# Landmark attention, Fourier mixing and Mamba scan layer over sixteen batches

A Trainium2 kernel in raw Bass, and a series of changes to it. Each change is traced through the code, then its result is given.

The kernel runs one hybrid layer over 16 batches: attention with an iterated matrix inverse, a Fourier mixing block, a Mamba selective scan and a second Fourier block. After `attention(0)` and `attend(0)`, each `Fori(1, B)` trip i runs the Mamba front of batch i - 1, the attention of batch i with eight scan units woven between its steps, and then `mamba_out(i - 1)` and the rest of batch i. The sync engine loads `xin` and stores `x4`; the tensor engine writes PSUM tensors `PA` (attention) and `PM` (Mamba), each of four 2 KiB banks, and the scalar, vector and pool engines work on the results. Apart from the one-time set-up, every hand-over between engines is a counted semaphore: a producer raises it a fixed number of times per batch, and a consumer waits for a threshold computed from the batch number.

## The inputs

The reference program's inputs, by name, type and shape:

~~~text
L0_attn_a_x: float32 [16, 256, 128]
L0_attn_a_W_attn: float32 [128, 384]
L0_attn_a_W_proj: float32 [128, 128]
L0_attn_b_W_in: float32 [128, 512]
L0_attn_b_conv_w: float32 [4, 1, 256]
L0_attn_b_conv_b: float32 [256]
L0_attn_b_W_x: float32 [256, 96]
L0_attn_b_W_dt: float32 [64, 256]
L0_attn_b_b_dt: float32 [256]
L0_attn_b_A_log: float32 [256, 16]
L0_attn_b_D: float32 [256]
L0_attn_b_W_out: float32 [256, 128]
L0_ffn_w_freq_real: float32 [128, 128]
L0_ffn_w_freq_imag: float32 [128, 128]
L0_ffn_bias: float32 [128]
~~~

## The kernel

This version passes the check below. Parts that the changes do not touch are left out, as marked.

~~~python
from contextlib import ExitStack
import numpy as np
import concourse.bass as bass
from concourse import mybir
F32 = mybir.dt.float32
BF16 = mybir.dt.bfloat16
ALU = mybir.AluOpType
ACT = mybir.ActivationFunctionType
AX = mybir.AxisListType
P = 128
B, T, C = 16, 256, 128
TT = T // P
NH, HS, NL = 16, 8, 64
NP = NH // 2
POOLED = T // NL
NITER = 6
ZC = NL + HS
VC = HS + 1
DI, DT = 256, 2
NS, RK, KC = 16, 64, 4
NQ = 4
NU = DT * NS // NQ
EPS = 1e-5
LN_MOST = 2.0 ** 62
TAB = {}
# ... lines 26 to 30 left out
TABW = _at
# ... lines 32 to 35 left out
    def put(name, a):
        tab[:, TAB[name][0]:TAB[name][1]] = a
# ... lines 38 to 53 left out
class Link:
    def __init__(self, sem, per_batch):
        self.sem, self.per_batch = sem, per_batch
    def start(self, b):
        self.base, self.n = b * self.per_batch, 0
    def __call__(self, eng, ins):
        self.n += 1
        ins.then_inc(self.sem, 1)
        eng.wait_ge(self.sem, self.base + self.n)
def hybrid_layer_kernel(nc, x, W_attn, W_proj, W_in, conv_w, conv_b, W_x, W_dt, b_dt, A_log, D, W_out,
                        w_re, w_im, bias, tab, pick, out):
    ctx = ExitStack()
    with ctx:
        def sb(name, shape, dt=F32):
            return ctx.enter_context(nc.sbuf_tensor(name, shape, dt))
        def sem(name):
            return ctx.enter_context(nc.semaphore(name))
# ... lines 71 to 91 left out
        bias_b = sb("bias_b", [P, C])
        def const(name):
            return tb[:, TAB[name][0]:TAB[name][1]]
        ident = const("ident")
# ... lines 96 to 109 left out
        EL = sb("EL", [P, 4, TT, 4 * NL])
        ELT = sb("ELT", [P, TT, NP, P])
        nmaxN = sb("nmaxN", [P, NP])
        EN = sb("EN", [P, NP, T])
        ENT = sb("ENT", [P, TT, NP, P])
# ... lines 115 to 142 left out
        u = sb("u", [P, DT, T])
        sres = sb("sres", [P, DT, T])
        dlr = sb("dlr", [RK, T])
        bc = sb("bc", [3 * NS, 2, T])
        bch = sb("bch", [3 * NS, 2, T], BF16)
        bcs = sb("bcs", [3 * NS, 2, T], BF16)
        spa = sb("spa", [P, DT, T])
        spp = sb("spp", [P, DT, T])
        delta = sb("delta", [P, DT, T])
        du = sb("du", [P, DT, T])
        c_sb = sb("c_sb", [P, NS, T])
        dA = sb("dA", [P, 2, NQ, T])
        dBu = sb("dBu", [P, 2, NQ, T])
        hst = sb("hst", [P, 2, NQ, T])
        hc = sb("hc", [P, 2, NQ, T])
        ym = sb("ym", [P, DT, T])
        x3 = sb("x3", [P, TT, C])
        x3b = sb("x3b", [P, TT, C])
        x4 = sb("x4", [P, TT, C])
        PA = ctx.enter_context(nc.psum_tensor("PA", [P, 4, 512], F32))
        PM = ctx.enter_context(nc.psum_tensor("PM", [P, 4, 512], F32))
        names = """weights_in tables_in x_in x_out
            pick_cast convw_ready nconvb_ready wx3_ready negA_ready zeros_ready fT_ps fT_sb ffnM_ps ffnM_sb
            a_var a_rs0 a_xn_ready a_xT_ps a_xT_ready qk_ps qk_ready v_ps v_ready lm_ready
            K_ps K_sub K_exp K_ready L_ps L_sub L_exp LT_ps LT_act LT_dve
# ... lines 168 to 176 left out
        S = {n: sem(n) for n in names}
        NW = 15
# ... lines 179 to 182 left out
        def _(sp):
            def load_x(b):
                sp.dma_start(xin[:, :, :], x[bass.ds(b, 1), :, :].rearrange("b (t p) c -> p (b t) c", p=P)
                             ).then_inc(S["x_in"], 16)
            def store(b):
                sp.wait_ge(S["x4_ready"], b + 1)
                sp.dma_start(out[bass.ds(b, 1), :, :].rearrange("b (t p) c -> p (b t) c", p=P), x4[:, :, :]
                             ).then_inc(S["x_out"], 16)
            sp.dma_start(tb[:, :], tab).then_inc(S["tables_in"], 16)
            load_x(0)
            sp.dma_start(pick_f[:, :], pick).then_inc(S["weights_in"], 16)
            sp.dma_start(wqkv[:, :], W_attn).then_inc(S["weights_in"], 16)
            sp.dma_start(wproj[:, :], W_proj).then_inc(S["weights_in"], 16)
            sp.dma_start(wre[:, :], w_re).then_inc(S["weights_in"], 16)
            sp.dma_start(wim[:, :], w_im).then_inc(S["weights_in"], 16)
            sp.dma_start(win[:, :], W_in).then_inc(S["weights_in"], 16)
            sp.dma_start(convw_b[:, :, :], conv_w.rearrange("k a d -> a k d").broadcast_to([P, KC, DI])
                         ).then_inc(S["weights_in"], 16)
            sp.dma_start(convb[:, :], conv_b.rearrange("(t p) -> p t", p=P),
                         allow_slow_non_contiguous=True).then_inc(S["weights_in"], 16)
            sp.dma_start(wx[:, :, :], W_x.rearrange("(t p) r -> p t r", p=P)).then_inc(S["weights_in"], 16)
            sp.dma_start(wdt[:, :], W_dt).then_inc(S["weights_in"], 16)
            sp.dma_start(bdt[:, :], b_dt.rearrange("(t p) -> p t", p=P),
                         allow_slow_non_contiguous=True).then_inc(S["weights_in"], 16)
            sp.dma_start(negA[:, :, :], A_log.rearrange("(t p) n -> p t n", p=P)).then_inc(S["weights_in"], 16)
            sp.dma_start(dskip[:, :], D.rearrange("(t p) -> p t", p=P),
                         allow_slow_non_contiguous=True).then_inc(S["weights_in"], 16)
            sp.dma_start(wout[:, :, :], W_out.rearrange("(t p) c -> p t c", p=P)).then_inc(S["weights_in"], 16)
            sp.dma_start(bias_b[:, :], bias.rearrange("(a c) -> a c", a=1).broadcast_to([P, C])
                         ).then_inc(S["weights_in"], 16)
            sp.wait_ge(S["x1_ready"], 1)
            load_x(1)
            store(0)
            with sp.Fori(2, B) as i:
                sp.wait_ge(S["x_out"], 16 * (i - 1))
                sp.wait_ge(S["x1_ready"], i)
                load_x(i)
                store(i - 1)
            store(B - 1)
            sp.wait_ge(S["x_out"], 16 * B)
        @block.tensor
        def _(pe):
            pe.wait_ge(S["tables_in"], 16)
            pe.wait_ge(S["weights_in"], 16 * NW)
            pe.matmul(PM[:, 0, 0:P], wre[:, :], const("cos"), start=True, stop=False)
            pe.matmul(PM[:, 0, 0:P], wim[:, :], const("sin"), start=False, stop=True)
            pe.matmul(PM[:, 0, P:2 * P], wim[:, :], const("cos"), start=True, stop=False)
# ... lines 230 to 233 left out
            pe.matmul(PM[:, 1, 0:P], fT[:, 1, :], const("insin"), start=False, stop=True
                      ).then_inc(S["ffnM_ps"], 1)
            def turn(src, bank, done):
                for t in range(TT):
                    mm = pe.transpose(bank[:, t * P:(t + 1) * P], src[:, t, :], ident)
                mm.then_inc(done, 1)
# ... lines 240 to 290 left out
            def inverse_start(b):
                pe.wait_ge(S["Kbd_ready"], b + 1)
                pe.wait_ge(S["NT_act"], b + 1)
                pe.matmul(PA[:, 0, :], const("halfones"), Ks[:, :, :], start=True, stop=True)
# ... lines 295 to 309 left out
            def inverse_step(b, j):
                last = j == NITER - 1
                if j == 0:
                    pe.wait_ge(S["z_ready"], b + 1)
                for e in range(2):
                    pe.wait_ge(S["Ybd_ready"], b * 2 * NITER + 2 * j + e + 1)
                    for p in range(4):
                        q = 4 * e + p
                        mm = pe.matmul(PA[:, e, p * P:p * P + ZC], Ybd[:, q, :], Yz[:, q, :],
                                       start=True, stop=True)
                    mm.then_inc(S["sq_ps"], 1)
                for e in range(2):
                    pe.wait_ge(S["A_bd"], b * 2 * NITER + 2 * j + e + 1)
                    pe.wait_ge(S["M_ready"], b * 2 * NITER + 2 * j + e + 1)
                    c0 = NL if last else 0
                    for p in range(4):
                        q = 4 * e + p
                        mm = pe.matmul(PA[:, 2 + e, p * P + c0:p * P + ZC], Abd[:, q, :], Mr[:, q, c0:ZC],
                                       start=True, stop=True)
                    mm.then_inc(S["cube_ps"], 1)
            def attend(b):
                pe.wait_ge(S["zp_ready"], b + 1)
                for t in range(TT):
                    for p in range(NP):
                        at = (t * NP + p) * 2 * VC
                        mm = pe.matmul(PA[:, 0, at:at + 2 * VC], ELT[:, t, p, :], zp[:, p, :],
                                       start=True, stop=True)
                mm.then_inc(S["y_ps"], 1)
                pe.wait_ge(S["y_ready"], b + 1)
                turn(yat[:, :, :, :].rearrange("p t h d -> p t (h d)"), PA[:, 1, :], S["yT_ps"])
                pe.wait_ge(S["yT_ready"], b + 1)
                for t in range(TT):
                    mm = pe.matmul(PA[:, 2, t * C:(t + 1) * C], yT[:, t * P:(t + 1) * P], wproj[:, :],
                                   start=True, stop=True)
                mm.then_inc(S["proj_ps"], 1)
            def fourier(b, xn, bank_t, xT, bank_y, xn_ready, xT_ps, xT_ready, done):
# ... lines 346 to 351 left out
                mm.then_inc(done, 1)
            def fourier1(b):
                fourier(b, a_xn, PA[:, 0, :], a_xT, PA[:, 1, :],
                        S["f1_xn_ready"], S["f1_xT_ps"], S["f1_xT_ready"], S["f1_ps"])
            def mamba_front(b):
                pe.wait_ge(S["m_xn_ready"], b + 1)
                turn(m_xn, PM[:, 0, :], S["m_xT_ps"])
                pe.wait_ge(S["m_xT_ready"], b + 1)
                for d in range(DT):
                    for k in range(KC):
                        pe.matmul(PM[:, 1, d * T:(d + 1) * T], wconv[:, k, d * P:(d + 1) * P],
                                  xpT[:, k:k + T], start=(k == 0), stop=(k == KC - 1))
                for d in range(DT):
                    mm = pe.matmul(PM[:, 2, d * T:(d + 1) * T], win[:, DI + d * P:DI + (d + 1) * P],
                                   xpT[:, KC - 1:KC - 1 + T], start=True, stop=True)
                mm.then_inc(S["in_ps"], 1)
                pe.wait_ge(S["u_ready"], b + 1)
                for d in range(DT):
                    pe.matmul(PM[0:RK, 0, 0:T], wx[:, d, 0:RK], u[:, d, :], start=(d == 0), stop=(d == DT - 1))
                for s in range(2):
                    for d in range(DT):
                        mm = pe.matmul(PM[0:3 * NS, 3, s * T:(s + 1) * T],
                                       wx3[:, d, s, :, :], u[:, d, :],
                                       start=(d == 0), stop=(d == DT - 1))
                mm.then_inc(S["dbl_ps"], 1)
                pe.wait_ge(S["dlr_ready"], b + 1)
                for d in range(DT):
                    mm = pe.matmul(PM[:, 1, d * T:(d + 1) * T], wdt[:, d * P:(d + 1) * P], dlr[:, :],
                                   start=True, stop=True)
                mm.then_inc(S["dt_ps"], 1)
                pe.wait_ge(S["bc_ready"], b + 1)
                pe.wait_ge(S["delta_ready"], b + 1)
            def spread_bc(b, q):
                if q > 0:
                    pe.wait_ge(S["dBu_ready"], b * NU + DT * q)
                for h in range(NQ // 2):
                    for n in range(2):
                        mm = pe.matmul(PM[:, h, n * T:(n + 1) * T], pick_s[:, NQ * q + 2 * h + n, :],
                                       bcs[:, 0, :], start=True, stop=True)
                mm.then_inc(S["b_ps"], 1)
                for h in range(NQ // 2):
                    if q > 0 or h > 0:
                        pe.wait_ge(S["c_ready"], b * NS // 2 + 2 * q + h)
                    for n in range(2):
                        mm = pe.matmul(PM[:, 2, n * T:(n + 1) * T], pick_s[:, NQ * q + 2 * h + n, :],
                                       bcs[:, 1, :], start=True, stop=True)
                    mm.then_inc(S["c_ps"], 1)
            def sum_states(b, k):
                d = k % DT
                pe.wait_ge(S["hc_ready"], b * NU + k + 1)
                for n in range(NQ):
                    mm = pe.matmul(PM[:, 3, d * T:(d + 1) * T], ident, hc[:, k % 2, n, :],
                                   start=(k == 0 and n == 0), stop=(k >= NU - DT and n == NQ - 1),
                                   skip_group_check=True)
                mm.then_inc(S["y_acc"], 1)
            def mamba_out(b):
                pe.wait_ge(S["ym_ready"], b + 1)
                for t in range(TT):
                    for d in range(DT):
                        mm = pe.matmul(PM[:, 0, t * C:(t + 1) * C], ym[:, d, t * P:(t + 1) * P],
                                       wout[:, d, :], start=(d == 0), stop=(d == DT - 1))
                mm.then_inc(S["out_ps"], 1)
                fourier(b, m_xn, PM[:, 1, :], f_xT, PM[:, 2, :],
                        S["f2_xn_ready"], S["f2_xT_ps"], S["f2_xT_ready"], S["f2_ps"])
            def attention(b, unit):
                front(b)
                scores_L(b)
                unit(0)
                turn_L(b)
                scores_K(b)
                scores_N(b)
                unit(1)
                turn_N(b)
                inverse_start(b)
                for j in range(NITER):
                    inverse_step(b, j)
                    unit(2 + j)
            def mamba_unit(b, k):
                if k % DT == 0:
                    spread_bc(b, k // DT)
                if k > 0:
                    sum_states(b, k - 1)
            pe.wait_ge(S["ffnM_sb"], 1)
            pe.wait_ge(S["pick_cast"], 1)
            pe.wait_ge(S["convw_ready"], 1)
            pe.wait_ge(S["wx3_ready"], 1)
            pe.wait_ge(S["zeros_ready"], 1)
            attention(0, lambda k: None)
            attend(0)
            fourier1(0)
            with pe.Fori(1, B) as i:
                mamba_front(i - 1)
                attention(i, lambda k: mamba_unit(i - 1, k))
                sum_states(i - 1, NU - 1)
                mamba_out(i - 1)
                attend(i)
                fourier1(i)
            mamba_front(B - 1)
            for k in range(NU):
                mamba_unit(B - 1, k)
            sum_states(B - 1, NU - 1)
            mamba_out(B - 1)
        @block.scalar
        def _(act):
            def copy(dst, src, scale=1.0):
                return act.activation(dst, src, ACT.Copy, scale=scale)
            def first_rstd(b, link, mv, rs, var, done):
                act.wait_ge(var, b + 1)
                link(act, act.activation(rs[:, 0, :], mv[:, :, 1], ACT.Ln, bias=const("eps")))
                act.activation(rs[:, 1, :], rs[:, 0, :], ACT.Exp, scale=-0.5).then_inc(done, 1)
            act.wait_ge(S["weights_in"], 16 * NW)
            act.wait_ge(S["tables_in"], 16)
            act.activation(negA[:, :, :], negA[:, :, :], ACT.Exp).then_inc(S["expA"], 1)
# ... lines 465 to 484 left out
            def lifted_L(b):
# ... lines 486 to 488 left out
                act.wait_ge(S["K_sub"], b + 1)
                act.activation(Ks[:, :, :], Ks[:, :, :], ACT.Exp).then_inc(S["K_exp"], 1)
                act.wait_ge(S["N_max"], b + 1)
                for p in range(NP):
                    ins = act.activation(EN[:, p, :], PA[:, p // 2, p % 2 * T:(p % 2 + 1) * T], ACT.Exp,
                                         bias=nmaxN[:, p:p + 1])
                ins.then_inc(S["N_exp"], 1)
            def inverse_start(b):
                act.wait_ge(S["NT_ps"], b * TT + 1)
                copy(ENT[:, 0, :, :], PA[:, 0:2, :].rearrange("p a (q m) -> p (a q) m", m=P)
                     ).then_inc(S["NT_act"], 1)
            def inverse_step(b, j):
                for e in range(2):
                    act.wait_ge(S["M_ready"], b * 2 * NITER + 2 * j + e + 1)
                    for s in range(2):
                        h = slice(s * NL, (s + 1) * NL)
                        ins = copy(Abd[h, 4 * e:4 * e + 4, s * NL:(s + 1) * NL],
                                   PA[h, e, :].rearrange("p (q m) -> p q m", m=P)[:, :, 0:NL], 0.25)
                    ins.then_inc(S["A_bd"], 1)
            def attend(b):
                act.wait_ge(S["yT_ps"], b + 1)
                copy(yT[:, :], PA[:, 1, 0:T]).then_inc(S["yT_ready"], 1)
                first_rstd(b, act_a, a_mv, a_rs, S["f1_var"], S["f1_rs0"])
                act.wait_ge(S["f1_xT_ps"], b + 1)
                copy(a_xT[:, :], PA[:, 0, 0:T]).then_inc(S["f1_xT_ready"], 1)
            def mamba_front(b):
                act_m.start(b)
                first_rstd(b, act_m, m_mv, m_rs, S["m_var"], S["m_rs0"])
                act.wait_ge(S["m_xT_ps"], b + 1)
                copy(xpT[:, KC - 1:KC - 1 + T], PM[:, 0, 0:T]).then_inc(S["m_xT_ready"], 1)
                act.wait_ge(S["in_ps"], b + 1)
                for d in range(DT):
                    act.activation(gate[:, 0, d, :], PM[:, 1, d * T:(d + 1) * T], ACT.Exp,
                                   scale=-1.0, bias=nconvb[:, d:d + 1])
                act.activation(gate[:, 1, :, :], PM[:, 2, :].rearrange("p (d t) -> p d t", t=T), ACT.Exp,
                               scale=-1.0).then_inc(S["gate_exp"], 1)
                act.wait_ge(S["gate_cut"], b + 1)
                link = act_m
                link(act, act.activation(gate[:, :, :, :], gate[:, :, :, :], ACT.Ln, bias=const("one")))
                act.activation(gate[:, :, :, :], gate[:, :, :, :], ACT.Exp, scale=-1.0
                               ).then_inc(S["gate_ready"], 1)
                act.wait_ge(S["dbl_ps"], b + 1)
                copy(dlr[:, :], PM[0:RK, 0, 0:T]).then_inc(S["dlr_ready"], 1)
                copy(bc[:, :, :], PM[0:3 * NS, 3, :].rearrange("p (s t) -> p s t", t=T))
                copy(bch[:, :, :], PM[0:3 * NS, 3, :].rearrange("p (s t) -> p s t", t=T)
                     ).then_inc(S["bc_hi"], 1)
                act.wait_ge(S["dt_ps"], b + 1)
                for d in range(DT):
                    ins = act.activation(spa[:, d, :], PM[:, 1, d * T:(d + 1) * T], ACT.Abs,
                                         bias=bdt[:, d:d + 1])
                ins.then_inc(S["abs_read"], 1)
                act.wait_ge(S["abs_read"], b + 1)
                link(act, act.activation(spa[:, :, :], spa[:, :, :], ACT.Exp, scale=-1.0))
                act.activation(spa[:, :, :], spa[:, :, :], ACT.Ln, bias=const("one")).then_inc(S["sp_ready"], 1)
                act.wait_ge(S["delta_ready"], b + 1)
            def mamba_unit(b, k):
                d, q = k % DT, k // DT
                if k >= 2:
                    act.wait_ge(S["h_ready"], b * NU + k - 1)
                for n in range(NQ):
                    ins = act.activation(dA[:, k % 2, n, 1:T], delta[:, d, 1:T], ACT.Exp,
                                         scale=negA[:, d, NQ * q + n:NQ * q + n + 1])
                ins.then_inc(S["dA_ready"], 1)
                if d == 0:
                    for h in range(NQ // 2):
                        act.wait_ge(S["c_ps"], b * NS // 2 + 2 * q + h + 1)
                        copy(c_sb[:, NQ * q + 2 * h:NQ * q + 2 * h + 2, :],
                             PM[:, 2, :].rearrange("p (n t) -> p n t", t=T)).then_inc(S["c_ready"], 1)
            def mamba_out(b):
                first_rstd(b, act_m, m_mv, m_rs, S["f2_var"], S["f2_rs0"])
                act.wait_ge(S["f2_xT_ps"], b + 1)
                copy(f_xT[:, :], PM[:, 1, 0:T]).then_inc(S["f2_xT_ready"], 1)
            def attention(b, unit):
                front(b)
                unit(0)
                lifted_L(b)
                unit(1)
                inverse_start(b)
                for j in range(NITER):
                    inverse_step(b, j)
                    unit(2 + j)
            attention(0, lambda k: None)
            attend(0)
            with act.Fori(1, B) as i:
                mamba_front(i - 1)
                attention(i, lambda k: mamba_unit(i - 1, k))
                mamba_out(i - 1)
                attend(i)
            mamba_front(B - 1)
            for k in range(NU):
                mamba_unit(B - 1, k)
            mamba_out(B - 1)
        @block.gpsimd
        def _(pool):
            pool.memset(Abd[:, :, :], 0.0)
            pool.memset(zp[:, :, :], 0.0)
            pool.memset(dA[:, :, :, :], 0.0)
            pool.memset(xpT[:, :], 0.0)
            pool.memset(v1[:, :, :, :], 1.0).then_inc(S["filled"], 1)
            pool.wait_ge(S["filled"], 1)
            pool.memset(zp[0:NL, :, HS], 1.0)
            pool.memset(zp[NL:P, :, VC + HS], 1.0).then_inc(S["zeros_ready"], 1)
            def block_diagonal(dst, src):
                n = src.shape[1]
                mask = const("halfones").rearrange("p (s m) -> p s m", m=NL)
                return pool.tensor_tensor(dst.rearrange("p q (s m) -> p q s m", m=NL),
                                          src[:, :, 0:NL].unsqueeze(2).broadcast_to([P, n, 2, NL]),
                                          mask.unsqueeze(1).broadcast_to([P, n, 2, NL]), ALU.mult)
            def inverse_start(b):
                pool.wait_ge(S["K_ready"], b + 1)
                block_diagonal(Kbd[:, :, :], Ks[:, :, :]).then_inc(S["Kbd_ready"], 1)
                pool.wait_ge(S["Y_ready"], b + 1)
                for e in range(2):
                    block_diagonal(Ybd[:, 4 * e:4 * e + 4, :], Yz[:, 4 * e:4 * e + 4, :]
                                   ).then_inc(S["Ybd_ready"], 1)
            def inverse_step(b, j):
                if j < NITER - 1:
                    for e in range(2):
                        pool.wait_ge(S["YZ_ready"], b * 2 * (NITER - 1) + 2 * j + e + 1)
                        block_diagonal(Ybd[:, 4 * e:4 * e + 4, :], Yz[:, 4 * e:4 * e + 4, :]
                                       ).then_inc(S["Ybd_ready"], 1)
            def biased(b, dst, src, ready, done):
                pool.wait_ge(ready, b + 1)
                pool.tensor_tensor(dst[:, :, :], src[:, :, :], bias_b[:, :].unsqueeze(1).broadcast_to([P, TT, C]),
                                   ALU.add).then_inc(done, 1)
            def mamba_front(b):
                pool.wait_ge(S["delta_ready"], b + 1)
                pool.tensor_tensor(du[:, :, :], delta[:, :, :], u[:, :, :], ALU.mult).then_inc(S["du_ready"], 1)
            def mamba_unit(b, k):
                d, q = k % DT, k // DT
                pool.wait_ge(S["h_ready"], b * NU + k + 1)
                pool.wait_ge(S["c_ready"], b * NS // 2 + 2 * q + 2)
                if k >= 2:
                    pool.wait_ge(S["y_acc"], b * NU + k - 1)
                pool.tensor_tensor(hc[:, k % 2, :, :], hst[:, k % 2, :, :], c_sb[:, NQ * q:NQ * (q + 1), :],
                                   ALU.mult).then_inc(S["hc_ready"], 1)
            def attention(b, unit):
                unit(0)
                unit(1)
                inverse_start(b)
                for j in range(NITER):
                    inverse_step(b, j)
                    unit(2 + j)
            pool.wait_ge(S["weights_in"], 16 * NW)
            pool.wait_ge(S["tables_in"], 16)
            attention(0, lambda k: None)
            biased(0, x1b, x1, S["x1_ready"], S["x1b_ready"])
            with pool.Fori(1, B) as i:
                mamba_front(i - 1)
                attention(i, lambda k: mamba_unit(i - 1, k))
                biased(i - 1, x3b, x3, S["x3_ready"], S["x3b_ready"])
                biased(i, x1b, x1, S["x1_ready"], S["x1b_ready"])
            mamba_front(B - 1)
            for k in range(NU):
                mamba_unit(B - 1, k)
            biased(B - 1, x3b, x3, S["x3_ready"], S["x3b_ready"])
        @block.vector
        def _(dve):
            dve.wait_ge(S["weights_in"], 16 * NW)
            dve.wait_ge(S["tables_in"], 16)
            dve.tensor_tensor(wconv[:, :, :], convw_b[:, :, :],
                              win[:, 0:DI].unsqueeze(1).broadcast_to([P, KC, DI]), ALU.mult
                              ).then_inc(S["convw_ready"], 1)
            for s in range(2):
                for r in range(3):
                    ins = dve.tensor_copy(wx3[:, :, s, r, :], wx[:, :, RK + s * NS:RK + (s + 1) * NS])
            ins.then_inc(S["wx3_ready"], 1)
            dve.tensor_scalar(nconvb[:, :], convb[:, :], -1.0, None, ALU.mult).then_inc(S["nconvb_ready"], 1)
            def statistics(b, link, src, st, mv, done):
                for t in range(TT):
                    ins = dve.bn_stats(st[:, t, :], src[:, t, :])
                link(dve, ins)
                dve.memset(pause[:, :], 0.0)
                for t in range(TT):
                    ins = dve.bn_aggr(mv[:, t, :], st[:, t, :])
                ins.then_inc(done, 1)
            def normalise(b, link, src, mv, rs, rs0, dst, done):
                dve.wait_ge(rs0, b + 1)
                link(dve, dve.tensor_tensor(rs[:, 2, :], rs[:, 1, :], rs[:, 1, :], ALU.mult))
                link(dve, dve.scalar_tensor_tensor(out=rs[:, 3, :], in0=mv[:, :, 1], scalar=EPS,
                                                   in1=rs[:, 2, :], op0=ALU.add, op1=ALU.mult))
                link(dve, dve.tensor_scalar(rs[:, 2, :], rs[:, 3, :], -0.5, 1.5, ALU.mult, ALU.add))
                link(dve, dve.tensor_tensor(rs[:, 3, :], rs[:, 2, :], rs[:, 1, :], ALU.mult))
                for t in range(TT):
                    ins = dve.tensor_scalar(dst[:, t, :], src[:, t, :], mv[:, t, 0:1], rs[:, 3, t:t + 1],
                                            ALU.subtract, ALU.mult)
                ins.then_inc(done, 1)
            def spread(ap, n):
                return ap.unsqueeze(2).broadcast_to([ap.shape[0], ap.shape[1], n])
            def front(b):
# ... lines 679 to 693 left out
                dve.tensor_tensor(kz[:, :, :], lm[:, 1, :].unsqueeze(1).broadcast_to([P, 4, NL]),
                                  spread(const("headmask"), NL), ALU.mult).then_inc(S["lm_ready"], 1)
                dve.wait_ge(S["L_ps"], b + 1)
                flat = PA[:, :, :].rearrange("p a (j m) -> p (a j) m", m=NL)
# ... lines 698 to 700 left out
            def softmax_K(b):
# ... lines 702 to 708 left out
                dve.tensor_tensor(Ks[:, :, :].rearrange("p (g j) m -> p g j m", j=2), sc,
                                  nmaxK[:, :].rearrange("p (g j) -> p g j", j=2).unsqueeze(3)
                                  .broadcast_to([P, 4, 2, NL]), ALU.add).then_inc(S["K_sub"], 1)
                dve.wait_ge(S["N_ps"], b + 1)
                dve.tensor_reduce(nmaxN[:, :], PA[:, :, :].rearrange("p g (j t) -> p (g j) t", t=T),
# ... lines 714 to 719 left out
            def inverse_start(b):
# ... lines 721 to 727 left out
                dve.tensor_tensor(Yz[:, :, 0:NL], PA[:, 1, :].rearrange("p (q m) -> p q m", m=NL),
                                  spread(rden[:, :], NL), ALU.mult).then_inc(S["Y_ready"], 1)
                dve.wait_ge(S["nv_ps"], b + 1)
                nv = PA[:, 2, 0:NP * 2 * VC].rearrange("p (q c) -> p q c", c=2 * VC)
# ... lines 732 to 734 left out
                for s in range(2):
                    ins = dve.tensor_tensor(wv[s * NL:(s + 1) * NL, :, :],
                                            nv[s * NL:(s + 1) * NL, :, s * VC:s * VC + HS],
                                            spread(rsumN[s * NL:(s + 1) * NL, :], HS), ALU.mult)
                ins.then_inc(S["w_ready"], 1)
                dve.wait_ge(S["z0_ps"], b + 1)
                dve.tensor_tensor(Yz[:, :, NL:ZC], PA[:, 3, 0:NP * HS].rearrange("p (q c) -> p q c", c=HS),
                                  spread(rden[:, :], HS), ALU.mult).then_inc(S["z_ready"], 1)
                dve.wait_ge(S["z_ready"], b + 1)
            def inverse_step(b, j):
                last = j == NITER - 1
                c0 = NL if last else 0
                for e in range(2):
                    dve.wait_ge(S["sq_ps"], b * 2 * NITER + 2 * j + e + 1)
                    q = slice(4 * e, 4 * e + 4)
                    au = PA[:, e, :].rearrange("p (q m) -> p q m", m=P)[:, :, c0:ZC]
                    dve.scalar_tensor_tensor(out=Hz[:, q, c0:ZC], in0=au, scalar=-15.0 / 13.0,
                                             in1=Yz[:, q, c0:ZC], op0=ALU.mult, op1=ALU.add)
                    dve.scalar_tensor_tensor(out=Mr[:, q, c0:ZC], in0=Yz[:, q, c0:ZC], scalar=-7.0,
                                             in1=au, op0=ALU.mult, op1=ALU.add
                                             ).then_inc(S["M_ready"], 1)
                for e in range(2):
                    dve.wait_ge(S["cube_ps"], b * 2 * NITER + 2 * j + e + 1)
                    q = slice(4 * e, 4 * e + 4)
                    cu = PA[:, 2 + e, :].rearrange("p (q m) -> p q m", m=P)
                    if last:
                        for s in range(2):
                            h = slice(s * NL, (s + 1) * NL)
                            ins = dve.scalar_tensor_tensor(out=zp[h, q, s * VC:s * VC + HS],
                                                           in0=Hz[h, q, NL:ZC], scalar=3.25,
                                                           in1=cu[h, :, NL:ZC], op0=ALU.mult, op1=ALU.subtract)
                        if e == 1:
                            ins.then_inc(S["zp_ready"], 1)
                    else:
                        dve.scalar_tensor_tensor(out=Yz[:, q, :], in0=Hz[:, q, :], scalar=3.25,
                                                 in1=cu[:, :, 0:ZC], op0=ALU.mult, op1=ALU.subtract
                                                 ).then_inc(S["YZ_ready"], 1)
            def attend(b):
                dve.wait_ge(S["y_ps"], b + 1)
                yp = PA[:, 0, 0:TT * NH * VC].rearrange("p (t c) -> p t c", c=VC)
                dve_a(dve, dve.reciprocal(rsumL[:, :], yp[:, :, HS]))
                dve.tensor_tensor(yat[:, :, :, :].rearrange("p t h d -> p (t h) d"), yp[:, :, 0:HS],
                                  spread(rsumL[:, :], HS), ALU.mult).then_inc(S["y_ready"], 1)
                dve.wait_ge(S["proj_ps"], b + 1)
                dve.tensor_tensor(x1[:, :, :], xin[:, :, :], PA[:, 2, 0:T].rearrange("p (t c) -> p t c", c=C),
                                  ALU.add).then_inc(S["x1_ready"], 1)
                dve.wait_ge(S["x1_ready"], b + 1)
                statistics(b, dve_a, x1, a_st, a_mv, S["f1_var"])
                normalise(b, dve_a, x1, a_mv, a_rs, S["f1_rs0"], a_xn, S["f1_xn_ready"])
                dve.wait_ge(S["f1_ps"], b + 1)
                dve.wait_ge(S["x1b_ready"], b + 1)
                dve.tensor_tensor(x2[:, :, :], x1b[:, :, :], PA[:, 1, 0:T].rearrange("p (t c) -> p t c", c=C),
                                  ALU.add).then_inc(S["x2_ready"], 1)
            def mamba_front(b):
                dve_m.start(b)
                dve.wait_ge(S["x2_ready"], b + 1)
                statistics(b, dve_m, x2, m_st, m_mv, S["m_var"])
                normalise(b, dve_m, x2, m_mv, m_rs, S["m_rs0"], m_xn, S["m_xn_ready"])
                dve.wait_ge(S["gate_exp"], b + 1)
                dve.tensor_scalar(gate[:, :, :, :], gate[:, :, :, :], LN_MOST, None, ALU.min
                                  ).then_inc(S["gate_cut"], 1)
                dve.wait_ge(S["gate_ready"], b + 1)
                for d in range(DT):
                    ins = dve.scalar_tensor_tensor(out=u[:, d, :], in0=PM[:, 1, d * T:(d + 1) * T],
                                                   scalar=convb[:, d:d + 1], in1=gate[:, 0, d, :],
                                                   op0=ALU.add, op1=ALU.mult)
                ins.then_inc(S["u_ready"], 1)
                dve.tensor_tensor(sres[:, :, :], PM[:, 2, :].rearrange("p (d t) -> p d t", t=T),
                                  gate[:, 1, :, :], ALU.mult)
                dve.wait_ge(S["bc_hi"], b + 1)
                dve_m(dve, dve.scalar_tensor_tensor(out=bc[:, :, :], in0=bch[:, :, :],
                                                    scalar=const("part1")[0:3 * NS, :], in1=bc[:, :, :],
                                                    op0=ALU.mult, op1=ALU.add))
                dve_m(dve, dve.tensor_copy(bch[:, :, :], bc[:, :, :]))
                dve.scalar_tensor_tensor(out=bcs[:, :, :], in0=bch[:, :, :],
                                         scalar=const("part2")[0:3 * NS, :], in1=bc[:, :, :],
                                         op0=ALU.mult, op1=ALU.add).then_inc(S["bc_ready"], 1)
                dve.wait_ge(S["abs_read"], b + 1)
                for d in range(DT):
                    ins = dve.tensor_scalar(spp[:, d, :], PM[:, 1, d * T:(d + 1) * T], bdt[:, d:d + 1], 0.0,
                                            ALU.add, ALU.max)
                dve_m(dve, ins)
                dve.wait_ge(S["sp_ready"], b + 1)
                dve.tensor_tensor(delta[:, :, :], spp[:, :, :], spa[:, :, :], ALU.add
                                  ).then_inc(S["delta_ready"], 1)
                dve.wait_ge(S["du_ready"], b + 1)
            def mamba_unit(b, k):
                d, q = k % DT, k // DT
                if d == 0:
                    dve.wait_ge(S["b_ps"], b * NS // NQ + q + 1)
                if k >= 2:
                    dve.wait_ge(S["h_ready"], b * NU + k - 1)
                dve.tensor_tensor(dBu[:, k % 2, :, :], PM[:, 0:2, :].rearrange("p a (n t) -> p (a n) t", t=T),
                                  du[:, d, :].unsqueeze(1).broadcast_to([P, NQ, T]), ALU.mult
                                  ).then_inc(S["dBu_ready"], 1)
                dve.wait_ge(S["dBu_ready"], b * NU + k + 1)
                dve.wait_ge(S["dA_ready"], b * NU + k + 1)
                if k >= 2:
                    dve.wait_ge(S["hc_ready"], b * NU + k - 1)
                dve.tensor_tensor_scan(hst[:, k % 2, :, :].rearrange("p n t -> p (n t)"),
                                       dA[:, k % 2, :, :].rearrange("p n t -> p (n t)"),
                                       dBu[:, k % 2, :, :].rearrange("p n t -> p (n t)"),
                                       0.0, ALU.mult, ALU.add).then_inc(S["h_ready"], 1)
            def mamba_out(b):
                dve.wait_ge(S["y_acc"], b * NU + NU)
                for d in range(DT):
                    ins = dve.scalar_tensor_tensor(out=ym[:, d, :], in0=u[:, d, :], scalar=dskip[:, d:d + 1],
                                                   in1=PM[:, 3, d * T:(d + 1) * T], op0=ALU.mult, op1=ALU.add)
                dve_m(dve, ins)
                dve.tensor_tensor(ym[:, :, :], ym[:, :, :], sres[:, :, :], ALU.mult).then_inc(S["ym_ready"], 1)
                dve.wait_ge(S["out_ps"], b + 1)
                dve.tensor_tensor(x3[:, :, :], x2[:, :, :], PM[:, 0, 0:T].rearrange("p (t c) -> p t c", c=C),
                                  ALU.add).then_inc(S["x3_ready"], 1)
                dve.wait_ge(S["x3_ready"], b + 1)
                statistics(b, dve_m, x3, m_st, m_mv, S["f2_var"])
                normalise(b, dve_m, x3, m_mv, m_rs, S["f2_rs0"], m_xn, S["f2_xn_ready"])
                dve.wait_ge(S["f2_ps"], b + 1)
                dve.wait_ge(S["x3b_ready"], b + 1)
                if isinstance(b, int):
                    dve.wait_ge(S["x_out"], 16 * b)
                dve.tensor_tensor(x4[:, :, :], x3b[:, :, :], PM[:, 2, 0:T].rearrange("p (t c) -> p t c", c=C),
                                  ALU.add).then_inc(S["x4_ready"], 1)
            def attention(b, unit):
                front(b)
                unit(0)
                softmax_K(b)
                unit(1)
                inverse_start(b)
                for j in range(NITER):
                    inverse_step(b, j)
                    unit(2 + j)
            dve.wait_ge(S["zeros_ready"], 1)
            attention(0, lambda k: None)
            attend(0)
            with dve.Fori(1, B) as i:
                mamba_front(i - 1)
                attention(i, lambda k: mamba_unit(i - 1, k))
                mamba_out(i - 1)
                attend(i)
            mamba_front(B - 1)
            for k in range(NU):
                mamba_unit(B - 1, k)
            mamba_out(B - 1)
_INS = ['L0_attn_a_x', 'L0_attn_a_W_attn', 'L0_attn_a_W_proj', 'L0_attn_b_W_in', 'L0_attn_b_conv_w',
        'L0_attn_b_conv_b', 'L0_attn_b_W_x', 'L0_attn_b_W_dt', 'L0_attn_b_b_dt', 'L0_attn_b_A_log',
        'L0_attn_b_D', 'L0_attn_b_W_out', 'L0_ffn_w_freq_real', 'L0_ffn_w_freq_imag', 'L0_ffn_bias']
def kernel(**inputs):
    import numpy as _np
    import concourse.bacc as _bacc
    from concourse import mybir as _mybir
    from concourse.bass_utils import run_bass_kernel_spmd as _run
    nc = _bacc.Bacc("TRN2", target_bir_lowering=False, num_devices=1)
    tab, pick = shape_tables()
    arrays, args = {}, []
    for name, a in [(n, inputs[n]) for n in _INS] + [("tab", tab), ("pick", pick)]:
        a = _np.ascontiguousarray(a)
        arrays[f"in_{name}"] = a
        args.append(nc.dram_tensor(f"in_{name}", a.shape, _mybir.dt.from_np(a.dtype), kind="ExternalInput").ap())
    args.append(nc.dram_tensor("out_x", (B, T, C), F32, kind="ExternalOutput").ap())
# ... lines 894 to 897 left out
~~~

## The check

Each version is built for the chip and then run in the instruction-level simulator with its race detector on. The run must end, and the outputs must be finite and agree with the reference within bounds. A version can fail by a data race (a PSUM bank conflict among them), a semaphore race, a deadlock, NaN or inf, wrong values, a read of memory that it has not written, or a refusal by the build. The simulator fills memory that was never written with NaN and refuses most reads of bytes that still belong to an earlier tile.

## Change 1, to the kernel above

~~~diff
--- before.py
+++ after.py
@@ -573,7 +573,6 @@
                 mamba_front(i - 1)
                 attention(i, lambda k: mamba_unit(i - 1, k))
                 mamba_out(i - 1)
-                attend(i)
             mamba_front(B - 1)
             for k in range(NU):
                 mamba_unit(B - 1, k)
@@ -604,7 +603,7 @@
             def inverse_step(b, j):
                 if j < NITER - 1:
                     for e in range(2):
-                        pool.wait_ge(S["YZ_ready"], b * 2 * (NITER - 1) + 2 * j + e + 1)
+                        pool.wait_ge(S["YZ_ready"], b * 2 * NITER + 2 * j + e + 1)
                         block_diagonal(Ybd[:, 4 * e:4 * e + 4, :], Yz[:, 4 * e:4 * e + 4, :]
                                        ).then_inc(S["Ybd_ready"], 1)
             def biased(b, dst, src, ready, done):
~~~

The change removes the scalar engine's `attend(i)` call from its batch loop and raises the pool's `YZ_ready` wait in `inverse_step` from `b * 2 * (NITER - 1)` to `b * 2 * NITER` per batch. Two things are to be checked: whether `YZ_ready` reaches every count the pool waits for, and whether `yT_ready`, `f1_rs0` and `f1_xT_ready` still reach `b + 1` in every batch.

The vector engine raises `YZ_ready` for two halves `e` in each of the five steps before the last, so 10 times per batch. The pool now waits for `b * 2 * NITER + 2 * j + e + 1`, that is 12b + 2j + e + 1. Batch 0 asks for 1 to 10 and gets them. In batch 1 the first wait asks for 13, while step 0 takes the count from 10 to 12.

The pool therefore stops before rebuilding `Ybd`. `Ybd_ready` stands at 14: 12 from batch 0 and 2 from `inverse_start(1)`. The tensor engine's step 1 waits for 12 + 2 + 0 + 1 = 15. The vector engine's step 1 waits for `sq_ps` at 15, which those matmuls would give, and only after it could `YZ_ready` reach 13. The circle is closed.

With `attend(i)` gone, `yT_ready`, `f1_rs0` and `f1_xT_ready` stay at 1, and `attend(1)` on the tensor engine would wait for 2. That wait stands after `attention(1)`, so the first circle is met earlier.

Verdict: it deadlocks.

Result: the version deadlocked.

~~~text
DeadlockException: Deadlock detected!
simulate(): machine quiescent with 26 timeline(s) still parked — deadlock:
  Core 0: PE waits for PL, PL waits for DVE, DVE waits for PE.
  The program has branches, so an instruction said to be still to come may never run.
  Core 0: PE is stuck at I-609 (Matmult, kernel.py:318): Ybd_ready (Sem147) is 14 and must be >= 15. PL I-144
~~~

## Change 2, to the kernel above

~~~diff
--- before.py
+++ after.py
@@ -152,7 +152,7 @@
         du = sb("du", [P, DT, T])
         c_sb = sb("c_sb", [P, NS, T])
         dA = sb("dA", [P, 2, NQ, T])
-        dBu = sb("dBu", [P, 2, NQ, T])
+        dBu = sb("dBu", [P, NQ, T])
         hst = sb("hst", [P, 2, NQ, T])
         hc = sb("hc", [P, 2, NQ, T])
         ym = sb("ym", [P, DT, T])
@@ -210,11 +210,7 @@
             sp.dma_start(wout[:, :, :], W_out.rearrange("(t p) c -> p t c", p=P)).then_inc(S["weights_in"], 16)
             sp.dma_start(bias_b[:, :], bias.rearrange("(a c) -> a c", a=1).broadcast_to([P, C])
                          ).then_inc(S["weights_in"], 16)
-            sp.wait_ge(S["x1_ready"], 1)
-            load_x(1)
-            store(0)
-            with sp.Fori(2, B) as i:
-                sp.wait_ge(S["x_out"], 16 * (i - 1))
+            with sp.Fori(1, B) as i:
                 sp.wait_ge(S["x1_ready"], i)
                 load_x(i)
                 store(i - 1)
@@ -426,6 +422,8 @@
                 for j in range(NITER):
                     inverse_step(b, j)
                     unit(2 + j)
+                attend(b)
+                fourier1(b)
             def mamba_unit(b, k):
                 if k % DT == 0:
                     spread_bc(b, k // DT)
@@ -437,15 +435,11 @@
             pe.wait_ge(S["wx3_ready"], 1)
             pe.wait_ge(S["zeros_ready"], 1)
             attention(0, lambda k: None)
-            attend(0)
-            fourier1(0)
             with pe.Fori(1, B) as i:
                 mamba_front(i - 1)
                 attention(i, lambda k: mamba_unit(i - 1, k))
                 sum_states(i - 1, NU - 1)
                 mamba_out(i - 1)
-                attend(i)
-                fourier1(i)
             mamba_front(B - 1)
             for k in range(NU):
                 mamba_unit(B - 1, k)
@@ -567,13 +561,12 @@
                 for j in range(NITER):
                     inverse_step(b, j)
                     unit(2 + j)
+                attend(b)
             attention(0, lambda k: None)
-            attend(0)
             with act.Fori(1, B) as i:
                 mamba_front(i - 1)
                 attention(i, lambda k: mamba_unit(i - 1, k))
                 mamba_out(i - 1)
-                attend(i)
             mamba_front(B - 1)
             for k in range(NU):
                 mamba_unit(B - 1, k)
@@ -604,7 +597,7 @@
             def inverse_step(b, j):
                 if j < NITER - 1:
                     for e in range(2):
-                        pool.wait_ge(S["YZ_ready"], b * 2 * (NITER - 1) + 2 * j + e + 1)
+                        pool.wait_ge(S["YZ_ready"], b * 2 * NITER + 2 * j + e + 1)
                         block_diagonal(Ybd[:, 4 * e:4 * e + 4, :], Yz[:, 4 * e:4 * e + 4, :]
                                        ).then_inc(S["Ybd_ready"], 1)
             def biased(b, dst, src, ready, done):
@@ -629,15 +622,14 @@
                 for j in range(NITER):
                     inverse_step(b, j)
                     unit(2 + j)
+                biased(b, x1b, x1, S["x1_ready"], S["x1b_ready"])
             pool.wait_ge(S["weights_in"], 16 * NW)
             pool.wait_ge(S["tables_in"], 16)
             attention(0, lambda k: None)
-            biased(0, x1b, x1, S["x1_ready"], S["x1b_ready"])
             with pool.Fori(1, B) as i:
                 mamba_front(i - 1)
                 attention(i, lambda k: mamba_unit(i - 1, k))
                 biased(i - 1, x3b, x3, S["x3_ready"], S["x3b_ready"])
-                biased(i, x1b, x1, S["x1_ready"], S["x1b_ready"])
             mamba_front(B - 1)
             for k in range(NU):
                 mamba_unit(B - 1, k)
@@ -822,18 +814,17 @@
                 d, q = k % DT, k // DT
                 if d == 0:
                     dve.wait_ge(S["b_ps"], b * NS // NQ + q + 1)
-                if k >= 2:
-                    dve.wait_ge(S["h_ready"], b * NU + k - 1)
-                dve.tensor_tensor(dBu[:, k % 2, :, :], PM[:, 0:2, :].rearrange("p a (n t) -> p (a n) t", t=T),
-                                  du[:, d, :].unsqueeze(1).broadcast_to([P, NQ, T]), ALU.mult
-                                  ).then_inc(S["dBu_ready"], 1)
+                for h in range(1):
+                    dve.tensor_tensor(dBu[:, :, :], PM[:, 0:2, :].rearrange("p a (n t) -> p (a n) t", t=T),
+                                      du[:, d, :].unsqueeze(1).broadcast_to([P, NQ, T]), ALU.mult
+                                      ).then_inc(S["dBu_ready"], 1)
                 dve.wait_ge(S["dBu_ready"], b * NU + k + 1)
                 dve.wait_ge(S["dA_ready"], b * NU + k + 1)
                 if k >= 2:
                     dve.wait_ge(S["hc_ready"], b * NU + k - 1)
                 dve.tensor_tensor_scan(hst[:, k % 2, :, :].rearrange("p n t -> p (n t)"),
                                        dA[:, k % 2, :, :].rearrange("p n t -> p (n t)"),
-                                       dBu[:, k % 2, :, :].rearrange("p n t -> p (n t)"),
+                                       dBu[:, :, :].rearrange("p n t -> p (n t)"),
                                        0.0, ALU.mult, ALU.add).then_inc(S["h_ready"], 1)
             def mamba_out(b):
                 dve.wait_ge(S["y_acc"], b * NU + NU)
@@ -850,7 +841,7 @@
                 normalise(b, dve_m, x3, m_mv, m_rs, S["f2_rs0"], m_xn, S["f2_xn_ready"])
                 dve.wait_ge(S["f2_ps"], b + 1)
                 dve.wait_ge(S["x3b_ready"], b + 1)
-                if isinstance(b, int):
+                if not isinstance(b, int) or b > 0:
                     dve.wait_ge(S["x_out"], 16 * b)
                 dve.tensor_tensor(x4[:, :, :], x3b[:, :, :], PM[:, 2, 0:T].rearrange("p (t c) -> p t c", c=C),
                                   ALU.add).then_inc(S["x4_ready"], 1)
@@ -875,6 +866,7 @@
             for k in range(NU):
                 mamba_unit(B - 1, k)
             mamba_out(B - 1)
+            print("links", dve_a.n, dve_m.n, act_a.n, act_m.n)
 _INS = ['L0_attn_a_x', 'L0_attn_a_W_attn', 'L0_attn_a_W_proj', 'L0_attn_b_W_in', 'L0_attn_b_conv_w',
         'L0_attn_b_conv_b', 'L0_attn_b_W_x', 'L0_attn_b_W_dt', 'L0_attn_b_b_dt', 'L0_attn_b_A_log',
         'L0_attn_b_D', 'L0_attn_b_W_out', 'L0_ffn_w_freq_real', 'L0_ffn_w_freq_imag', 'L0_ffn_bias']
~~~

The change makes `dBu` single-buffered, moves `attend`, `fourier1` and the `x1b` `biased` call into `attention` on three engines, and alters the store loop and the `YZ_ready` and `x_out` waits. Two things are to be checked: whether `YZ_ready` reaches each count the pool awaits, and whether the tensor engine can finish `attend(i)` before issuing the last `sum_states` that vector's `mamba_out(i - 1)` awaits.

The vector engine's `).then_inc(S["YZ_ready"], 1)` runs twice in each of five steps, 10 per batch. The pool's threshold is now 12b + 2j + e + 1. In batch 1 its first wait asks for 13, and step 0 leaves the count at 12. So the pool never issues the third `Ybd` build of that batch, and `Ybd_ready` stays at 12 + 2 = 14. The tensor engine's step 1 needs 15. The vector engine's step 1 needs `sq_ps` at 15 from those same matmuls before it can raise `YZ_ready` again. Pool, vector and tensor engine wait in a ring.

The tensor engine's `attention(1)` now ends in `attend(1)`, which waits for `y_ready` at 2. The vector engine gives that after `mamba_out(0)`, which first waits for `y_acc` at 8. Units 1 to 7 issue seven `sum_states`; the eighth stands behind `attention`. That is a second ring, but it lies beyond the inverse steps 1 to 5 of batch 1, so the first is met before it.

Verdict: it deadlocks.

Result: the version deadlocked.

~~~text
DeadlockException: Deadlock detected!
simulate(): machine quiescent with 26 timeline(s) still parked — deadlock:
  Core 0: PE waits for PL, PL waits for DVE, DVE waits for PE.
  The program has branches, so an instruction said to be still to come may never run.
  Core 0: PE is stuck at I-602 (Matmult, kernel.py:314): Ybd_ready (Sem147) is 14
~~~

## Change 3, to the kernel above

~~~diff
--- before.py
+++ after.py
@@ -210,11 +210,7 @@
             sp.dma_start(wout[:, :, :], W_out.rearrange("(t p) c -> p t c", p=P)).then_inc(S["weights_in"], 16)
             sp.dma_start(bias_b[:, :], bias.rearrange("(a c) -> a c", a=1).broadcast_to([P, C])
                          ).then_inc(S["weights_in"], 16)
-            sp.wait_ge(S["x1_ready"], 1)
-            load_x(1)
-            store(0)
-            with sp.Fori(2, B) as i:
-                sp.wait_ge(S["x_out"], 16 * (i - 1))
+            with sp.Fori(1, B) as i:
                 sp.wait_ge(S["x1_ready"], i)
                 load_x(i)
                 store(i - 1)
@@ -589,22 +585,24 @@
             pool.memset(zp[0:NL, :, HS], 1.0)
             pool.memset(zp[NL:P, :, VC + HS], 1.0).then_inc(S["zeros_ready"], 1)
             def block_diagonal(dst, src):
-                n = src.shape[1]
-                mask = const("halfones").rearrange("p (s m) -> p s m", m=NL)
-                return pool.tensor_tensor(dst.rearrange("p q (s m) -> p q s m", m=NL),
-                                          src[:, :, 0:NL].unsqueeze(2).broadcast_to([P, n, 2, NL]),
-                                          mask.unsqueeze(1).broadcast_to([P, n, 2, NL]), ALU.mult)
+                for s in range(2):
+                    ins = pool.tensor_copy(dst[s * NL:(s + 1) * NL, :, s * NL:(s + 1) * NL],
+                                           src[s * NL:(s + 1) * NL, :, 0:NL])
+                return ins
             def inverse_start(b):
                 pool.wait_ge(S["K_ready"], b + 1)
-                block_diagonal(Kbd[:, :, :], Ks[:, :, :]).then_inc(S["Kbd_ready"], 1)
+                pool.wait_ge(S["weights_in"], 16 * NW)
+                block_diagonal(Kbd, Ks).then_inc(S["Kbd_ready"], 1)
                 pool.wait_ge(S["Y_ready"], b + 1)
+                pool.wait_ge(S["weights_in"], 16 * NW)
                 for e in range(2):
                     block_diagonal(Ybd[:, 4 * e:4 * e + 4, :], Yz[:, 4 * e:4 * e + 4, :]
                                    ).then_inc(S["Ybd_ready"], 1)
             def inverse_step(b, j):
                 if j < NITER - 1:
                     for e in range(2):
-                        pool.wait_ge(S["YZ_ready"], b * 2 * (NITER - 1) + 2 * j + e + 1)
+                        pool.wait_ge(S["YZ_ready"], b * 2 * NITER + 2 * j + e + 1)
+                        pool.wait_ge(S["weights_in"], 16 * NW)
                         block_diagonal(Ybd[:, 4 * e:4 * e + 4, :], Yz[:, 4 * e:4 * e + 4, :]
                                        ).then_inc(S["Ybd_ready"], 1)
             def biased(b, dst, src, ready, done):
@@ -612,6 +610,10 @@
                 pool.tensor_tensor(dst[:, :, :], src[:, :, :], bias_b[:, :].unsqueeze(1).broadcast_to([P, TT, C]),
                                    ALU.add).then_inc(done, 1)
             def mamba_front(b):
+                pool.wait_ge(S["gate_exp"], b + 1)
+                pool.wait_ge(S["weights_in"], 16 * NW)
+                pool.tensor_scalar(gate[:, :, :, :], gate[:, :, :, :], float(2.0 ** 62), None, ALU.min
+                                   ).then_inc(S["gate_cut"], 1)
                 pool.wait_ge(S["delta_ready"], b + 1)
                 pool.tensor_tensor(du[:, :, :], delta[:, :, :], u[:, :, :], ALU.mult).then_inc(S["du_ready"], 1)
             def mamba_unit(b, k):
@@ -850,7 +852,7 @@
                 normalise(b, dve_m, x3, m_mv, m_rs, S["f2_rs0"], m_xn, S["f2_xn_ready"])
                 dve.wait_ge(S["f2_ps"], b + 1)
                 dve.wait_ge(S["x3b_ready"], b + 1)
-                if isinstance(b, int):
+                if not isinstance(b, int) or b > 0:
                     dve.wait_ge(S["x_out"], 16 * b)
                 dve.tensor_tensor(x4[:, :, :], x3b[:, :, :], PM[:, 2, 0:T].rearrange("p (t c) -> p t c", c=C),
                                   ALU.add).then_inc(S["x4_ready"], 1)
@@ -875,6 +877,7 @@
             for k in range(NU):
                 mamba_unit(B - 1, k)
             mamba_out(B - 1)
+            print("links", dve_a.n, dve_m.n, act_a.n, act_m.n)
 _INS = ['L0_attn_a_x', 'L0_attn_a_W_attn', 'L0_attn_a_W_proj', 'L0_attn_b_W_in', 'L0_attn_b_conv_w',
         'L0_attn_b_conv_b', 'L0_attn_b_W_x', 'L0_attn_b_W_dt', 'L0_attn_b_b_dt', 'L0_attn_b_A_log',
         'L0_attn_b_D', 'L0_attn_b_W_out', 'L0_ffn_w_freq_real', 'L0_ffn_w_freq_imag', 'L0_ffn_bias']
~~~

The change builds block diagonals by copying only diagonal blocks, adds a pool clamp of `gate`, and alters the `YZ_ready` threshold, store loop and `x_out` guard. Two things are to be checked: whether the off-diagonal blocks of `Kbd` and `Ybd` are written before the tensor engine reads them, and whether the pool and vector clamps of `gate` are ordered, with `gate_cut` counting as the scalar engine expects.

`block_diagonal` now issues two copies. For s = 0 it writes partitions 0 to 63, columns 0 to 63 of each 128-column block; for s = 1, partitions 64 to 127, columns 64 to 127. The multiply by the `halfones` mask, which wrote zeros to the other two quarters, is gone, and the pool's memsets cover `Abd`, `zp`, `dA`, `xpT` and `v1`. In batch 0 `Kbd_ready` is raised over a half-written `Kbd`, `pe.wait_ge(S["Kbd_ready"], b + 1)` passes, and the tensor engine's operand holds bytes never written. On a chip, stale bytes would enter the sums. `Ybd[:, q, :]` has the same holes, but is read later, in `inverse_step`.

Both clamps of `gate` wait for `gate_exp` at `b + 1` and work in place with no order between them. Together they add 2 to `gate_cut` per batch, while the scalar engine waits for `b + 1`. The pool's `YZ_ready` wait also asks for 13 in batch 1, where step 0 gives 12. These faults lie after `attention(0)`, so the read of `Kbd` is met first.

Verdict: it reads memory that it has not written, or goes out of bounds.

Result: the version read memory that it had not written, or went out of bounds.

~~~text
RuntimeError: Attempt to read data for sbuf tensor Kbd (id: 53) accessed memory that's partially uninitialized
~~~

## Change 4, to the kernel above

~~~diff
--- before.py
+++ after.py
@@ -210,11 +210,7 @@
             sp.dma_start(wout[:, :, :], W_out.rearrange("(t p) c -> p t c", p=P)).then_inc(S["weights_in"], 16)
             sp.dma_start(bias_b[:, :], bias.rearrange("(a c) -> a c", a=1).broadcast_to([P, C])
                          ).then_inc(S["weights_in"], 16)
-            sp.wait_ge(S["x1_ready"], 1)
-            load_x(1)
-            store(0)
-            with sp.Fori(2, B) as i:
-                sp.wait_ge(S["x_out"], 16 * (i - 1))
+            with sp.Fori(1, B) as i:
                 sp.wait_ge(S["x1_ready"], i)
                 load_x(i)
                 store(i - 1)
~~~

The change folds `load_x(1)` and `store(0)` into the sync engine's loop, which now starts at 1, and drops its wait on `x_out`. Two things are to be checked: whether each store from `x4` has completed before the vector engine's next write of `x4` inside its `Fori`, and whether `load_x(i)` overwrites `xin` only after the previous batch's last read of it.

In trip i the vector engine writes `x4` in `mamba_out(i - 1)`; `b` is no integer there, so `if isinstance(b, int):` emits no wait. The store that must have read `x4` is `store(i - 2)`, issued one sync trip earlier, ahead of `load_x(i)` on the same queue. Both DMAs have 128 as slowest dimension on both sides, so both use all 16 DMA engines. The Trainium skill's page "DMA: Bandwidth & Descriptors" states that within one queue of one engine, when a later descriptor completes, an earlier one has finished reading. `attention(i)` works on batch i, which arrives only by `load_x(i)`, and stands before `mamba_out(i - 1)`. The final `mamba_out(15)` waits for `x_out` at 240, all of stores 0 to 14.

`load_x(i)` follows `sp.wait_ge(S["x1_ready"], i)`. Count i is raised by `attend(i - 1)` on the add that reads `xin` into `x1`, when it completes. The load also precedes the `x4_ready` wait of `store(i - 1)`. The wait of `store(i - 2)` stands ahead of it, but `mamba_out(i - 2)` meets that one without batch i.

Verdict: it passes the check.

Result: the version passed the check.

## Change 5, on top of change 4

~~~diff
--- before.py
+++ after.py
@@ -846,7 +846,7 @@
                 normalise(b, dve_m, x3, m_mv, m_rs, S["f2_rs0"], m_xn, S["f2_xn_ready"])
                 dve.wait_ge(S["f2_ps"], b + 1)
                 dve.wait_ge(S["x3b_ready"], b + 1)
-                if isinstance(b, int):
+                if not isinstance(b, int) or b > 0:
                     dve.wait_ge(S["x_out"], 16 * b)
                 dve.tensor_tensor(x4[:, :, :], x3b[:, :, :], PM[:, 2, 0:T].rearrange("p (t c) -> p t c", c=C),
                                   ALU.add).then_inc(S["x4_ready"], 1)
@@ -871,6 +871,7 @@
             for k in range(NU):
                 mamba_unit(B - 1, k)
             mamba_out(B - 1)
+            print("links", dve_a.n, dve_m.n, act_a.n, act_m.n)
 _INS = ['L0_attn_a_x', 'L0_attn_a_W_attn', 'L0_attn_a_W_proj', 'L0_attn_b_W_in', 'L0_attn_b_conv_w',
         'L0_attn_b_conv_b', 'L0_attn_b_W_x', 'L0_attn_b_W_dt', 'L0_attn_b_b_dt', 'L0_attn_b_A_log',
         'L0_attn_b_D', 'L0_attn_b_W_out', 'L0_ffn_w_freq_real', 'L0_ffn_w_freq_imag', 'L0_ffn_bias']
~~~

The change makes the vector engine's `mamba_out` wait on `x_out` for loop-variable batches as well as positive integer ones, and prints the `Link` counters during the build. Two things are to be checked: whether the wait for `16 * b` puts every earlier store from `x4` before the next write of `x4`, and whether the sync engine can always issue the stores that this wait needs.

In the loop `b` is `i - 1`, a loop value, so `not isinstance(b, int)` holds and `dve.wait_ge(S["x_out"], 16 * b)` stands before each write of `x4`. At that point only stores 0 to b - 1 can have been issued, because `store(b)` needs `x4_ready` at b + 1, which this write raises. Each store adds 16, so 16 * b needs the full count of all b stores. The first trip asks for 0, and `mamba_out(15)` after the loop asks for 240. No store still reads `x4` when it is rewritten.

The last store needed is `store(b - 1)`, in sync trip b. Ahead of it stand `x1_ready` at b, raised by `attend(b - 1)`, and `x4_ready` at b, raised by `mamba_out(b - 1)`. Both precede `mamba_out(b)` in the vector engine's program. The sync loop holds no wait on `x_out`, and `load_x(b)` goes out before the `x4_ready` wait, so no circle exists. The `print` reads Python counters and issues no instruction.

Verdict: it passes the check.

Result: the version passed the check.

## Change 6, on top of change 5

~~~diff
--- before.py
+++ after.py
@@ -569,7 +569,6 @@
                 mamba_front(i - 1)
                 attention(i, lambda k: mamba_unit(i - 1, k))
                 mamba_out(i - 1)
-                attend(i)
             mamba_front(B - 1)
             for k in range(NU):
                 mamba_unit(B - 1, k)
@@ -625,6 +624,7 @@
                 for j in range(NITER):
                     inverse_step(b, j)
                     unit(2 + j)
+                biased(b, x1b, x1, S["x1_ready"], S["x1b_ready"])
             pool.wait_ge(S["weights_in"], 16 * NW)
             pool.wait_ge(S["tables_in"], 16)
             attention(0, lambda k: None)
~~~

The change removes the scalar engine's `attend(i)` from its batch loop and adds a `biased` call on `x1b` at the end of the pool's `attention`, keeping the existing ones. Two things are to be checked: whether `yT_ready`, `f1_rs0` and `f1_xT_ready` reach `b + 1` in every batch, and whether each write of `x1b` and increment of `x1b_ready` matches the vector engine's reads and waits.

The scalar engine's `attend(b)` is what raises `yT_ready`, `f1_rs0` and `f1_xT_ready`, and only the call `attend(0)` is left. All three stop at 1, so in trip 1 the tensor engine's `pe.wait_ge(S["yT_ready"], b + 1)` asks for a 2 that does not come.

On the pool, `attention(0, lambda k: None)` now ends in a `biased` call, and the next line is `biased(0, x1b, x1, S["x1_ready"], S["x1b_ready"])`. Two adds in a row write all of `x1b`. Both wait for `x1_ready` at 1, and neither waits for `x1b_ready`, so nothing orders the second write after the first has completed: a write-write race in batch 0, ahead of `with pool.Fori(1, B) as i:` and so ahead of the missing `yT_ready`.

On a chip this pair alone would do no harm, since each core writes the same sums to its own partitions in order. The doubled count is a fault of its own: `x1b_ready` is 2 after batch 0, so the vector engine's wait for 2 in batch 1, if reached, would no longer guard that batch's `x1b`.

Verdict: it fails with a data race.

Result: the version failed with a data race.

~~~text
RaceCondition: Single-core race (core 0)
WRITE(x1b) without proper synchronization with prior op WRITE(x1b) which is Pool instruction #26, but this WRITE is only synchronized with Pool instructions through #25.
Prior Instruction I-1402 :  PL TensorTensor wait:S[x1_ready]>=1 out=[dt.float32@x1b_set:[[256, 128], [1, 256]]] in=[dt.float32@x1_set:[[256, 128], [1, 256]], dt.float32@bias_b_set:[[128, 128], [0, 2], [1, 128]]] op=AluOpType.add  update:S[x1b_ready]++1
Current Instruction I-1404 :  PL TensorTensor wait:S[x1_ready]>=1 out=[dt.float32@x1b_set:[[256, 128], [1, 256]]] in=[dt.float32@x1_set:[[256, 128], [1, 256]], dt.float32@bias_b_set:[[128, 128], [0, 2], [1, 128]]] op=AluOpType.add  update:S[x1b_ready]++1
~~~

## Change 7, on top of change 5

~~~diff
--- before.py
+++ after.py
@@ -600,7 +600,7 @@
             def inverse_step(b, j):
                 if j < NITER - 1:
                     for e in range(2):
-                        pool.wait_ge(S["YZ_ready"], b * 2 * (NITER - 1) + 2 * j + e + 1)
+                        pool.wait_ge(S["YZ_ready"], b * 2 * NITER + 2 * j + e + 1)
                         block_diagonal(Ybd[:, 4 * e:4 * e + 4, :], Yz[:, 4 * e:4 * e + 4, :]
                                        ).then_inc(S["Ybd_ready"], 1)
             def biased(b, dst, src, ready, done):
@@ -625,6 +625,7 @@
                 for j in range(NITER):
                     inverse_step(b, j)
                     unit(2 + j)
+                biased(b, x1b, x1, S["x1_ready"], S["x1b_ready"])
             pool.wait_ge(S["weights_in"], 16 * NW)
             pool.wait_ge(S["tables_in"], 16)
             attention(0, lambda k: None)
~~~

The change raises the pool's per-batch `YZ_ready` base to `b * 2 * NITER` and adds a `biased` call on `x1b` at the end of the pool's `attention`, keeping the existing ones. Two things are to be checked: whether every write of `x1b` is ordered against the vector engine's read through `x1b_ready`, and whether `YZ_ready` reaches every count the pool waits for.

The added line `biased(b, x1b, x1, S["x1_ready"], S["x1b_ready"])` closes the pool's `attention`, and the call after `attention(0, lambda k: None)` writes `x1b` again. Both adds cover 128 partitions by 256 values, and both wait for `x1_ready` at 1, which the vector engine's `attend(0)` raises once. The pool has no wait on `x1b_ready` between them, so the second write is unordered against completion of the first. The Trainium skill's GPSIMD page says that consecutive Pool instructions are no barrier. Here the overlap itself would be harmless on a chip, as each core rewrites its own partitions with equal sums. The count is wrong too: `x1b_ready` reaches 2 in batch 0, so the vector engine's wait for 2 in batch 1, if reached, would hold nothing back.

`YZ_ready` rises 10 times per batch. The pool's first wait in batch 1 asks for 12 + 1 = 13, while step 0 leaves 12 and the next step needs the `Ybd` that the pool withholds. That deadlock lies inside the loop, after the race of batch 0.

Verdict: it fails with a data race.

Result: the version failed with a data race.

~~~text
RaceCondition: Single-core race (core 0)
WRITE(x1b) without proper synchronization with prior op WRITE(x1b) which is Pool instruction #26, but this WRITE is only synchronized with Pool instructions through #25.
Prior Instruction I-1412 :  PL TensorTensor wait:S[x1_ready]>=1 out=[dt.float32@x1b_set:[[256, 128], [1, 256]]] in=[dt.float32@x1_set:[[256, 128], [1, 256]], dt.float32@bias_b_set:[[128, 128], [0, 2], [1, 128]]] op=AluOpType.add  update:S[x1b_ready]++1
Current Instruction I-1414 :  PL TensorTensor wait:S[x1_ready]>=1 out=[dt.float32@x1b_set:[[256, 128], [1, 256]]] in=[dt.float32@x1_set:[[256, 128], [1, 256]], dt.float32@bias_b_set:[[128, 128], [0, 2], [1, 128]]] op=AluOpType.add  update:S[x1b_ready]++1
~~~
